# A change to a kernel

A Trainium2 kernel in raw Bass. Each change is traced through the code before it is run; then its result is given, and at the end why.

## The inputs

The reference program's inputs, by name, type and shape:

~~~text
L0_attn_x: float32 [32, 256, 128]
L0_attn_Wq: float32 [128, 128]
L0_attn_bq: float32 [128]
L0_attn_Wk: float32 [128, 128]
L0_attn_bk: float32 [128]
L0_attn_Wv: float32 [128, 128]
L0_attn_bv: float32 [128]
L0_attn_Wo: float32 [128, 128]
L0_attn_bo: float32 [128]
L0_attn_gamma: float32 [128]
L0_attn_beta: float32 [128]
L0_ffn_gate_w: float32 [8, 128]
L0_ffn_w_gate: float32 [8, 512, 128]
L0_ffn_w_up: float32 [8, 512, 128]
L0_ffn_w_down: float32 [8, 128, 512]
~~~

## The kernel

This version passes the check below. Parts that the changes do not touch are left out, as marked.

~~~python
import concourse.bass as bass
from concourse import mybir
from contextlib import ExitStack
B, S, D, H, E, I = 32, 256, 128, 16, 8, 512
DH = D // H
CAP = S // E * 2
P = 128
ST = S // P
IT = I // P
EPS = 1e-5
SCALE = float(DH) ** -0.5
# ... lines 12 to 19 stand in the diff
GB = 8
NG = B // GB
M = E // 2
def add(q, k):
    return q + k if k else q
def live(q, c):
    return not isinstance(q, int) or 0 <= 4 * q + c < B
def has_prior(q, c, n):
    return not isinstance(q, int) or 4 * q + c >= n
def batch(q, c, d):
    return add(q, (c + d) // 4), (c + d) % 4
def nth(q, c, k, m):
    return add(4 * k * q, k * c + m)
MISC = (("xnT", -3), ("logit", -3), ("OT", -1), ("onT", -1), ("Wo", -1), ("hT", 3), ("nmT", 1), ("QK", 3), ("V", 3))
def misc_use(q, c, name):
    if not isinstance(q, int):
        return add(4 * len(MISC) * q, len(MISC) * (c - LOOP0) + misc_use(0, LOOP0, name))
    s, n = 4 * q + c, 0
    for t in range(FIRST, s + 1):
        for use, d in MISC:
            if t == s and use == name:
                return n
            n += 0 <= t + d < B
    raise ValueError(name)
def build(nc, x, Wq, bq, Wk, bk, Wv, bv, Wo, bo, gamma, beta, gate, wg, wu, wd, pe_tab, out):
    F32, F32R, BF16, U32 = mybir.dt.float32, mybir.dt.float32r, mybir.dt.bfloat16, mybir.dt.uint32
    ALU, ACT, AX = mybir.AluOpType, mybir.ActivationFunctionType, mybir.AxisListType
    top = ExitStack()
    names = [0]
    def sem(name):
        return top.enter_context(nc.semaphore(name))
    def steps(eng, run):
        for s in range(FIRST, LOOP0):
            run(s // 4, s % 4)
        with eng.Fori(0, NLOOP) as g:
            for j in range(4):
                run(add(g, (LOOP0 + j) // 4), (LOOP0 + j) % 4)
        for s in range(LOOP0 + 4 * NLOOP, LAST + 1):
            run(s // 4, s % 4)
    with top:
        def sb(name, shape, dt=F32, ctx=top):
            return ctx.enter_context(nc.sbuf_tensor(name, shape, dt))
        def ps(name, shape, dt=F32, ctx=top):
            return ctx.enter_context(nc.psum_tensor(name, shape, dt))
        x1_dram = nc.dram_tensor("x1_scratch", (B, P, ST, D), F32, kind="Internal").ap()
        xn_dram = nc.dram_tensor("xn_scratch", (B, P, ST, D), F32, kind="Internal").ap()
        wg_sb = sb("wg_sb", [P, E, I])
        wu_sb = sb("wu_sb", [P, E, I])
        wd_sb = sb("wd_sb", [P, E, IT, D])
        ident = sb("ident", [P, P])
        identb = sb("identb", [P, P], BF16)
        logits = sb("logits", [P, ST, B, E])
        slot_token = sb("slot_token", [P, B, M])
        slot_gate = sb("slot_gate", [P, B, M])
# ... lines 74 to 79 stand in the diff
        with ExitStack() as actx:
            def sa(name, shape, dt=F32):
                return sb(name, shape, dt, actx)
            qks = sa("qks", [P, NB4, H, 2, S], BF16)
            qs, ks = qks[:, :, :, 0], qks[:, :, :, 1]
            vst = sa("vst", [P, NB4, ST, H, 32])
            probs = sa("probs", [P, 4, 4, S])
            h_bo = sa("h_bo", [P, NB4, ST, D])
            x_in = sa("x_in", [P, 2, ST, D])
            x_res = sa("x_res", [P, 2, ST, D])
            xn1 = sa("xn1", [P, ST, D])
            h = sa("h", [P, 2, ST, D])
            hT = sa("hT", [P, S])
            qk = sa("qk", [P, 2, S])
            qk_part = sa("qk_part", [P, 6, S], BF16)
            qk_rest = sa("qk_rest", [P, 2, S])
            nm = sa("nm", [P, 2, ST, H])
            nm_part = sa("nm_part", [P, ST, 3, H], BF16)
            nm_rest = sa("nm_rest", [P, ST, H])
            nmT = sa("nmT", [3 * H, S], BF16)
            o_aug = sa("o_aug", [P, 2, S])
            o_rec = sa("o_rec", [P, ST * H])
            o_norm = sa("o_norm", [P, ST, D])
            onT = sa("onT", [P, S])
            y = sa("y", [P, ST, D])
            z2 = sa("z2", [P, ST, D])
            z2g = sa("z2g", [P, ST, D])
            z2b = sa("z2b", [P, ST, D])
            z3 = sa("z3", [P, ST, D])
            x1 = sa("x1", [P, 2, ST, D])
            xn2 = sa("xn2", [P, 2, ST, D])
            xnT = sa("xnT", [P, S])
            stats = [sa(f"stats{n}", [P, ST, 6]) for n in range(4)]
            ks_f32 = ks.bitcast(F32)
# ... lines 114 to 132 left out
            spread = [sem(f"spread{n}") for n in range(NB4)]
            nm_spread = [sem(f"nm_spread{n}") for n in range(NB4)]
            x1_stored = [sem(f"x1_stored{n}") for n in range(2)]
            xn_stored = [sem(f"xn_stored{n}") for n in range(2)]
            misc_full, misc_free = sem("misc_full"), sem("misc_free")
            s_done, max_done = sem("s_done"), sem("max_done")
            st_done, exp_done, av_done = sem("st_done"), sem("exp_done"), sem("av_done")
            oaug_done, orec_done = sem("oaug_done"), sem("orec_done")
# ... lines 141 to 150 left out
            v_done = sem("v_done")
# ... lines 152 to 167 left out
            with nc.Block() as block:
                @block.sync
                def _(sp):
# ... lines 171 to 173 left out
                    for dst, src in ((bq_sb, bq), (bk_sb, bk), (bv_col, bv)):
                        sp.dma_start(dst[:], src.rearrange("(d a) -> d a", a=1)).then_inc(small_loaded, 16)
                    for dst, src in ((bo_sb, bo), (gam_sb, gamma), (bet_sb, beta)):
                        sp.dma_start(dst[:], src.rearrange("(a d) -> a d", a=1).broadcast_to([P, D])).then_inc(small_loaded, 16)
                    sp.dma_start(pe_sb[:], pe_tab.rearrange("(t p) d -> p t d", p=P)).then_inc(small_loaded, 16)
                    def run(q, c):
                        b4, c4 = batch(q, c, 4)
                        if live(b4, c4):
                            if has_prior(b4, c4, 2):
                                sp.wait_ge(norm_done[0], nth(b4, c4, 2, -2))
                            settled(sp)
                            sp.dma_start(x_in[:, c4 % 2], x_rows(x, b4, c4)).then_inc(x_loaded[c4 % 2], 16)
                        b, cc = batch(q, c, -1)
                        if live(b, cc):
                            if has_prior(b, cc, 2):
                                sp.wait_ge(x1_done, nth(b, cc, 1, -1))
                            settled(sp)
                            sp.dma_start(x_res[:, cc % 2], x_rows(x, b, cc)).then_inc(res_loaded[cc % 2], 16)
                        b, cc = batch(q, c, -2)
                        if live(b, cc):
                            sp.wait_ge(x1_done, nth(b, cc, 1, 1))
                            settled(sp)
                            sp.dma_start(scratch(x1_dram, b, cc), x1[:, cc % 2]).then_inc(x1_stored[cc % 2], 16)
                            sp.wait_ge(norm_done[3], nth(b, cc, 2, 2))
                            settled(sp)
                            sp.dma_start(scratch(xn_dram, b, cc), xn2[:, cc % 2]).then_inc(xn_stored[cc % 2], 16)
                        b, cc = batch(q, c, 1)
                        if live(b, cc):
                            sp.wait_ge(misc_free, add(misc_use(q, c, "nmT"), 1))
                            sp.dma_start(qs[MROW:MROW + 3, cc], nmT[:]).then_inc(nm_spread[cc], 16)
                        b, cc = batch(q, c, 3)
                        if live(b, cc):
                            if has_prior(b, cc, 4):
# ... lines 207 to 213 stand in the diff
                                    newest = max(qpart, kpart)
                                    sp.wait_ge((part0_done, part1_done, part2_done)[newest], nth(b, cc, 1, 1))
                                    settled(sp)
                                sp.dma_start(qks[n * DH:(n + 1) * DH, cc],
                                             qk_part[:, qpart:4 + kpart:3 + kpart - qpart]).then_inc(spread[cc], 16)
                    steps(sp, run)
                    for n in range(2):
                        sp.wait_ge(x1_stored[n], 16 * (B // 2))
                        sp.wait_ge(xn_stored[n], 16 * (B // 2))
                @block.gpsimd
                def _(pool):
# ... lines 225 to 235 stand in the diff
                        pool.tensor_tensor(out=pebo[:, t], in0=pe_sb[:, t], in1=bvo[:], op=ALU.add).then_inc(pebo_done, 1)
                    pool.wait_ge(pebo_done, ST)
                    def rsqrt(n, b, c):
                        if has_prior(b, c, 1):
                            pool.wait_ge(norm_done[n], nth(b, c, 2, 0))
                        pool.wait_ge(mv_done[n], nth(b, c, 2, 2))
                        settled(pool)
                        pool.tensor_scalar(out=veps[n][:], in0=mv[n][:, :, 1], scalar1=EPS, scalar2=None, op0=ALU.add
                                           ).then_inc(veps_done[n], 1)
                        if n in nmrstd:
                            pool.tensor_scalar(out=negmean[n][:], in0=mv[n][:, :, 0], scalar1=-1.0, scalar2=None, op0=ALU.mult
                                               ).then_inc(negmean_done[n], 1)
                        pool.wait_ge(veps_done[n], nth(b, c, 1, 1))
                        pool.tensor_tensor(out=rstd[n][:], in0=veps[n][:], in1=neghalf[:], op=ALU.pow
                                           ).then_inc(rstd_done[n], 1)
                        if n in nmrstd:
                            pool.wait_ge(negmean_done[n], nth(b, c, 1, 1))
                            pool.wait_ge(rstd_done[n], nth(b, c, 1, 1))
                            pool.tensor_tensor(out=nmrstd[n][:], in0=negmean[n][:], in1=rstd[n][:], op=ALU.mult
                                               ).then_inc(nmrstd_done[n], 1)
                    def run(q, c):
                        b2, c2 = batch(q, c, -2)
                        b3, c3 = batch(q, c, 3)
                        b1, c1 = batch(q, c, -1)
                        bm, cm = batch(q, c, 1)
                        if live(b3, c3):
                            rsqrt(0, b3, c3)
                        if live(b2, c2):
                            rsqrt(2, b2, c2)
                        if live(b3, c3):
                            pool.wait_ge(norm_done[0], nth(b3, c3, 2, 2))
                            if has_prior(b3, c3, 2):
                                pool.wait_ge(qk_done, nth(b3, c3, 1, -1))
                            pool.tensor_tensor(out=h[:, c3 % 2], in0=xn1[:], in1=pe_sb[:], op=ALU.add
                                               ).then_inc(h_done, 1)
                        if live(b2, c2):
                            pool.wait_ge(norm_done[2], nth(b2, c2, 2, 2))
                            pool.wait_ge(res_loaded[c2 % 2], add(32 * b2, 16 * (c2 // 2) + 16))
                            if has_prior(b2, c2, 2):
                                pool.wait_ge(x1_stored[c2 % 2], add(32 * b2, 16 * (c2 // 2)))
                                pool.wait_ge(norm_done[3], nth(b2, c2, 2, -2))
                            pool.tensor_tensor(out=x1[:, c2 % 2], in0=z3[:], in1=x_res[:, c2 % 2], op=ALU.add
                                               ).then_inc(x1_done, 1)
                        if live(bm, cm):
                            v = nm[:, cm % 2]
                            pool.wait_ge(max_done, nth(bm, cm, 16, 16))
                            if has_prior(bm, cm, 1):
                                pbm, pcm = batch(bm, cm, -1)
# ... lines 284 to 286 left out
                            pool.wait_ge(nm0_done, nth(bm, cm, 1, 1))
                            pool.tensor_tensor(out=nm_rest[:], in0=v, in1=nm_part[:, :, 0], op=ALU.subtract).then_inc(nmr_done, 1)
                            pool.wait_ge(nmr_done, nth(bm, cm, 1, 1))
                            settled(pool)
                            pool.tensor_copy(nm_part[:, :, 1], nm_rest[:]).then_inc(nm1_done, 1)
                            pool.wait_ge(nm1_done, nth(bm, cm, 1, 1))
                            pool.tensor_tensor(out=nm_part[:, :, 2], in0=nm_rest[:], in1=nm_part[:, :, 1],
                                               op=ALU.subtract).then_inc(nm2_done, 1)
                        if live(b2, c2):
                            rsqrt(3, b2, c2)
                        if live(b3, c3):
                            if has_prior(b3, c3, 4):
                                pool.wait_ge(misc_free, add(misc_use(q, c, "Wo"), 1))
                            pool.tensor_tensor(out=h_bo[:, c3], in0=xn1[:], in1=pebo[:], op=ALU.add
                                               ).then_inc(hbo_done, 1)
                        if live(b1, c1):
                            rsqrt(1, b1, c1)
# ... lines 304 to 307 left out
                        if live(b1, c1):
                            pool.wait_ge(norm_done[1], nth(b1, c1, 2, 2))
                            for t in range(ST):
                                pool.tensor_tensor(out=z2g[:, t], in0=z2[:, t], in1=gam_sb[:], op=ALU.mult).then_inc(gam_done, 1)
                            pool.wait_ge(gam_done, nth(b1, c1, 2, 2))
                            if has_prior(b1, c1, 1):
                                pool.wait_ge(norm_done[2], nth(b1, c1, 2, 0))
# ... lines 315 to 322 left out
                def _(act):
# ... lines 324 to 338 left out
                    def run(q, c):
                        b1, c1 = batch(q, c, -1)
                        b2, c2 = batch(q, c, -2)
                        b3, c3 = batch(q, c, 3)
                        br, cr = batch(q, c, -3)
                        if live(br, cr):
                            act.wait_ge(misc_full, add(misc_use(q, c, "xnT"), 1))
                            nc.scalar.copy(xnT[:], misc[:, 0:S]).then_inc(misc_free, 1)
                        slot(q, c, 0)
                        if live(b1, c1):
                            act.wait_ge(av_done, nth(b1, c1, 8, 8))
                            nc.scalar.copy(o_aug[:], ps_av[:]).then_inc(oaug_done, 1)
                        if live(br, cr):
                            act.wait_ge(misc_full, add(misc_use(q, c, "logit"), 1))
# ... lines 353 to 356 left out
                            nc.scalar.copy(dst, misc[:, 0:ST * E].rearrange("p (t b e) -> p t b e", b=1, e=E)
                                           ).then_inc(misc_free, 1)
# ... lines 359 to 364 left out
                        if live(b1, c1):
                            act.wait_ge(misc_full, add(misc_use(q, c, "onT"), 1))
                            nc.scalar.copy(onT[:], misc[:, 0:S]).then_inc(misc_free, 1)
                        slot(q, c, 3)
                        slot(q, c, 4)
                        if live(b3, c3):
                            act.wait_ge(misc_full, add(misc_use(q, c, "hT"), 1))
                            nc.scalar.copy(hT[:], misc[:, 0:S]).then_inc(misc_free, 1)
                        slot(q, c, 5)
                        if live(b2, c2):
                            if has_prior(b2, c2, 2):
                                act.wait_ge(xn_stored[c2 % 2], add(32 * b2, 16 * (c2 // 2)))
                            norm_apply(3, b2, c2, xn2[:, c2 % 2], x1[:, c2 % 2])
                        if live(b3, c3):
                            act.wait_ge(misc_full, add(misc_use(q, c, "QK"), 1))
                            if has_prior(b3, c3, 1):
                                pb, pc = batch(b3, c3, -1)
                                act.wait_ge(spread[pc], add(16 * NPROD * pb, 16 * NPROD))
                            else:
                                act.wait_ge(small_loaded, 16 * NSMALL)
                            for n, bias in enumerate((bq_sb, bk_sb)):
                                nc.scalar.activation(qk[:, n], misc[:, n * S:(n + 1) * S], ACT.Identity,
                                                     bias=bias[:]).then_inc((qk_done, misc_free)[n], 1)
                            act.wait_ge(misc_free, add(misc_use(q, c, "QK"), 1))
                            act.wait_ge(qk_done, nth(b3, c3, 1, 1))
                            nc.scalar.copy(qk_part[:, 0::3], qk[:]).then_inc(part0_done, 1)
                        slot(q, c, 6)
                        if live(b3, c3):
                            act.wait_ge(misc_full, add(misc_use(q, c, "V"), 1))
                            if has_prior(b3, c3, 4):
                                act.wait_ge(av_done, nth(b3, c3, 8, -24))
                            else:
                                act.wait_ge(v_done, 3)
                            vd = vst[:, c3].rearrange("p t (g s) c -> p t g (s c)", s=2)
                            src = misc[:, 0:S].rearrange("p (t g s c) -> p t g s c", t=ST, s=2, c=DH)
                            for s2 in range(2):
                                nc.scalar.copy(vd[:, :, :, 48 * s2:48 * s2 + DH], src[:, :, :, s2]).then_inc((v_done, misc_free)[s2], 1)
                        slot(q, c, 7)
                        if live(b3, c3):
                            act.wait_ge(rest_done, nth(b3, c3, 1, 1))
                            nc.scalar.copy(qk_part[:, 1::3], qk_rest[:]).then_inc(part1_done, 1)
# ... lines 406 to 416 stand in the diff
                    dve.wait_ge(v_done, 3)
                    dve.wait_ge(small_loaded, 16 * NSMALL)
                    dve.tensor_copy(bv_wide[:], bv_col[:].broadcast_to([P, D])).then_inc(bvo_done, 1)
                    dve.wait_ge(bvo_ps, 1)
                    dve.tensor_tensor(out=bvo[:], in0=misc[:, 0:D], in1=bo_sb[:], op=ALU.add).then_inc(bvo_done, 1)
                    heads16 = misc[:].rearrange("p (h c) -> p h c", c=16)
                    def norm_stats(n, b, c, src):
                        if has_prior(b, c, 1):
                            dve.wait_ge(mv_done[n], nth(b, c, 2, 0))
                        for t in range(ST):
                            dve.bn_stats(out=stats[n][:, t], in_=src[:, t]).then_inc(stats_done[n], 1)
                    def norm_aggr(n, b, c):
                        if has_prior(b, c, 1):
                            dve.wait_ge(norm_done[n], nth(b, c, 2, 0))
                        dve.wait_ge(stats_done[n], nth(b, c, 2, 2))
                        settled(dve)
                        for t in range(ST):
                            dve.bn_aggr(out=mv[n][:, t], in_=stats[n][:, t]).then_inc(mv_done[n], 1)
                    def norm_apply(n, b, c, dst, src):
                        dve.wait_ge(rstd_done[n], nth(b, c, 1, 1))
                        for t in range(ST):
                            dve.tensor_scalar(out=dst[:, t], in0=src[:, t], scalar1=mv[n][:, t, 0:1],
                                              scalar2=rstd[n][:, t:t + 1], op0=ALU.subtract, op1=ALU.mult
                                              ).then_inc(norm_done[n], 1)
                    def slot_max(q, c, k):
                        b, cc = batch(q, c, 1 if k < 8 else 2)
                        if not live(b, cc):
                            return
                        kk = (k + 8) % 16
                        t, hh = kk // 8, kk % 8 * 2
                        dve.wait_ge(s_done, nth(b, cc, 16, kk + 1))
                        dve.tensor_reduce(out=nm[:, cc % 2, t, hh:hh + 2], in_=ps_s[k % 2][:], axis=AX.X, op=ALU.max,
                                          negate=True).then_inc(max_done, 1)
                    def run(q, c):
                        bm, cm = batch(q, c, 1)
                        b1, c1 = batch(q, c, -1)
# ... lines 453 to 458 stand in the diff
                                    pb, pc = batch(bm, cm, -1)
                                    dve.wait_ge(nm_spread[pc], add(16 * pb, 16))
                                dve.tensor_copy(nmT[:], misc[0:3 * H, 0:S // 2].bitcast(BF16)).then_inc(misc_free, 1)
                            slot_max(q, c, k)
                            if k == 0 and live(b3, c3):
                                dve.wait_ge(x_loaded[c3 % 2], add(32 * b3, 16 * (c3 // 2) + 16))
                                norm_stats(0, b3, c3, x_in[:, c3 % 2])
                            if k == 0 and live(b2, c2):
                                dve.wait_ge(bet_done, nth(b2, c2, 2, 2))
                                norm_stats(2, b2, c2, z2b)
                            if k == 1 and live(b3, c3):
# ... lines 470 to 483 stand in the diff
                            if k == 6 and live(b2, c2):
                                dve.wait_ge(x1_done, nth(b2, c2, 1, 1))
                                norm_stats(3, b2, c2, x1[:, c2 % 2])
                            if k == 7 and live(b1, c1):
                                dve.wait_ge(misc_full, add(misc_use(q, c, "Wo"), 1))
                                dve.wait_ge(hbo_done, nth(b1, c1, 1, 1))
                                dve.tensor_tensor(out=y[:], in0=misc[:, 0:S].rearrange("p (t d) -> p t d", d=D),
                                                  in1=h_bo[:, c1], op=ALU.add).then_inc(misc_free, 1)
                            if k == 7 and live(b2, c2):
                                norm_aggr(3, b2, c2)
                            if k == 8 and live(b1, c1):
                                dve.wait_ge(misc_free, add(misc_use(q, c, "Wo"), 1))
                                norm_stats(1, b1, c1, y)
                            if k == 9 and live(b1, c1):
                                norm_aggr(1, b1, c1)
                            if k == 12 and live(b1, c1):
                                norm_apply(1, b1, c1, z2, y)
# ... lines 501 to 507 stand in the diff
                    pe.wait_ge(bvo_done, 2)
                    def slot_scores(q, c, k):
                        b, cc = batch(q, c, 1 if k < 8 else 2)
                        if not live(b, cc):
                            return
                        kk = (k + 8) % 16
                        t, hh = kk // 8, kk % 8 * 2
                        if kk == 0:
                            pe.wait_ge(spread[cc], add(16 * NPROD * b, 16 * NPROD))
                        if kk >= 2 or has_prior(b, cc, 1):
                            pe.wait_ge(max_done, nth(b, cc, 16, kk - 1))
                        for n in range(2):
                            last = nc.tensor.matmul(ps_s[k % 2][:, n], qs[0:MROW, cc, hh + n, t * P:(t + 1) * P],
                                                    ks[0:MROW, cc, hh + n, :], start=True, stop=True)
                        last.then_inc(s_done, 1)
                    def heads(u):
                        j, s2, kt = u // 4, u // 2 % 2, u % 2
                        return j, s2, kt, [8 * j + 2 * g + s2 for g in range(4)]
                    def slot_st(q, c, u):
                        if not live(q, c):
                            return
                        j, s2, kt, hs = heads(u)
                        if u == 0:
                            pe.wait_ge(nm_spread[c], add(16 * q, 16))
                        if u >= 2 or has_prior(q, c, 1):
                            pe.wait_ge(exp_done, nth(q, c, 8, u - 1))
                        for g, hd in enumerate(hs):
                            last = nc.tensor.matmul(ps_st[u % 2][:, g], ks[0:KROWS, c, hd, kt * P:(kt + 1) * P],
                                                    qs[0:KROWS, c, hd, :], start=True, stop=True)
                        last.then_inc(st_done, 1)
                    def slot_av(q, c, u):
                        if not live(q, c):
                            return
# ... lines 541 to 545 left out
                        for g, hd in enumerate(hs):
                            last = nc.tensor.matmul(ps_av[32 * g:32 * g + 32, j], vst[:, c, kt, hd], probs[:, u % 4, g],
                                                    start=(s2 == 0 and kt == 0), stop=(s2 == 1 and kt == 1))
                        last.then_inc(av_done, 1)
                    def free(q, c, name):
                        n = misc_use(q, c, name)
                        if not isinstance(n, int) or n > 0:
                            pe.wait_ge(misc_free, n)
                    def run(q, c):
                        bm, cm = batch(q, c, 1)
                        b1, c1 = batch(q, c, -1)
                        b2, c2 = batch(q, c, -2)
                        b3, c3 = batch(q, c, 3)
                        br, cr = batch(q, c, -3)
                        if live(br, cr):
# ... lines 561 to 564 left out
                            last.then_inc(misc_full, 1)
                        for k in range(16):
# ... lines 567 to 570 left out
                            if k % 2 == 0:
                                if u:
                                    slot_av(q, c, u - 1)
                                else:
                                    slot_av(b1, c1, 7)
                            if k == 1 and live(br, cr):
                                free(q, c, "logit")
                                for t in range(ST):
                                    last = nc.tensor.matmul(misc[:, t * E:(t + 1) * E], xnT[:, t * P:(t + 1) * P],
                                                            gate_sb[:], start=True, stop=True)
                                last.then_inc(misc_full, 1)
                            if k == 2 and live(b1, c1):
                                pe.wait_ge(oaug_done, nth(b1, c1, 1, 1))
                                free(q, c, "OT")
                                for t in range(ST):
                                    for j in range(2):
                                        last = nc.tensor.transpose(misc[:, (2 * t + j) * P:(2 * t + j + 1) * P],
                                                                   o_aug[:, j, t * P:(t + 1) * P], ident[:])
                                last.then_inc(misc_full, 1)
                            if k == 5 and live(b1, c1):
                                free(q, c, "onT")
                                for t in range(ST):
                                    last = nc.tensor.transpose(misc[:, t * P:(t + 1) * P], o_norm[:, t], ident[:])
                                last.then_inc(misc_full, 1)
                            if k == 6 and live(b1, c1):
                                free(q, c, "Wo")
                                for t in range(ST):
                                    last = nc.tensor.matmul(misc[:, t * D:(t + 1) * D], onT[:, t * P:(t + 1) * P], wo_sb[:],
                                                            start=True, stop=True)
                                last.then_inc(misc_full, 1)
                            if k == 8 and live(b3, c3):
                                pe.wait_ge(h_done, nth(b3, c3, 1, 1))
                                free(q, c, "hT")
# ... lines 604 to 610 stand in the diff
                                for t in range(ST):
                                    last = nc.tensor.transpose(misc[0:3 * H, t * P // 2:(t + 1) * P // 2].bitcast(BF16),
                                                               nm_part[:, t].rearrange("p a h -> p (a h)"), identb[:])
                                last.then_inc(misc_full, 1)
                            if k == 11 and live(b3, c3):
                                free(q, c, "QK")
                                for n, w in enumerate((wq_sb, wk_sb)):
                                    last = nc.tensor.matmul(misc[:, n * S:(n + 1) * S], w[:], hT[:], start=True, stop=True)
                                last.then_inc(misc_full, 1)
                            if k == 13 and live(b3, c3):
                                free(q, c, "V")
                                for t in range(ST):
                                    last = nc.tensor.matmul(misc[:, t * D:(t + 1) * D], hT[:, t * P:(t + 1) * P], wv_sb[:],
                                                            start=True, stop=True)
                                last.then_inc(misc_full, 1)
                    steps(pe, run)
        w_hi = [sb(f"w_hi{n}", [P, E, I], F32R) for n in range(2)]
        w_lo = [sb(f"w_lo{n}", [P, E, I], F32R) for n in range(2)]
        with ExitStack() as rctx:
            def sr(name, shape, dt=F32):
                return sb(name, shape, dt, rctx)
            R = B * E // P
            RB = B // R
            ex = sr("ex", [P, ST * B, E])
            aff = sr("aff", [P, ST, B, E])
            row = sr("row", [P, ST * B])
            rowr = sr("rowr", [P, ST * B])
            scan = sr("scan", [P, R, S])
            top_gate = sr("top_gate", [P, R, 2, CAP])
            top_idx = sr("top_idx", [P, R, CAP], U32)
            top_token = sr("top_token", [P, R, 2, CAP])
            ps_aff = ps("ps_aff", [P, R, S], F32, rctx)
            ps_top = ps("ps_top", [P, R, 2, P], F32, rctx)
# ... lines 644 to 647 left out
            with nc.Block() as block:
                @block.vector
                def _(dve):
# ... lines 651 to 656 left out
                    wide = lambda v: v[:].rearrange("p (n a) -> p n a", a=1).broadcast_to([P, ST * B, E])
# ... lines 658 to 661 left out
                    link(dve.reciprocal(rowr[:], row[:]))
                    link(dve.tensor_tensor(out=aff[:].rearrange("p t b e -> p (t b) e"), in0=ex[:], in1=wide(rowr), op=ALU.mult))
# ... lines 664 to 711 left out
        with ExitStack() as ectx:
# ... lines 713 to 770 left out
            with nc.Block() as block:
# ... lines 772 to 807 left out
                def _(pool):
# ... lines 809 to 812 left out
                    def rstd_of(g, b):
# ... lines 814 to 817 left out
                        pool.tensor_scalar(out=negm[:], in0=emv[:, b % 2, :, 0], scalar1=-1.0, scalar2=None, op0=ALU.mult).then_inc(negm_done, 1)
# ... lines 819 to 823 left out
                        pool.tensor_tensor(out=nmr[:, b % 2], in0=negm[:], in1=ers[:, b % 2], op=ALU.mult).then_inc(nmr_done, 1)
# ... lines 825 to 903 left out
                def _(dve):
# ... lines 905 to 911 left out
                                              op0=ALU.is_equal).then_inc(done, 1)
                    def pick_rows(g, b):
                        if not isinstance(g, int) or g > 0 or b >= 2:
                            dve.wait_ge(pickT_ps, val(GB, g, b - 1))
                        one_hot(pick[:, b % 2], tok_pick, b, pick_done)
                    def put_rows(g, b):
                        if b >= NBX:
                            dve.wait_ge(f_ps, val(GB, g, b - NBX + 1))
                        one_hot(put[:, b % NBX], tok_put, b, put_done)
                    def gathered_lo(g, b):
                        dve.wait_ge(glo_ps, val(GB, g, b + 1))
                        dve.tensor_copy(xeT_lo[:, :, b * CAP:(b + 1) * CAP], ps_u[b % 2][:].rearrange("p (e j) -> p e j", e=E)
                                        ).then_inc(xelo_done, 1)
                    def last_stats(g, b):
                        dve.wait_ge(emv_done, val(2 * GB, g, 2 * max(b - 1, 0) + 1))
                        dve.wait_ge(f_ps, val(GB, g, b + 1))
                        for t in range(ST):
                            dve.bn_stats(out=est[:, b % 2, t], in_=ps_f[b % 2][:, t]).then_inc(est_done, 1)
                    def last_aggr(g, b):
                        dve.wait_ge(est_done, val(2 * GB, g, 2 * b + 2))
                        dve.wait_ge(nmr_done, val(GB, g, max(b - 1, 0) + 1))
                        settled(dve)
                        for t in range(ST):
                            dve.bn_aggr(out=emv[:, b % 2, t], in_=est[:, b % 2, t]).then_inc(emv_done, 1)
                    def weighted(g, m):
                        dve.wait_ge(down_ps, val(M, g, m + 1))
                        dve.tensor_tensor(out=xe[:, m], in0=ps_d[:], in1=gat[:, :, m:m + 1].broadcast_to([P, GB, D]), op=ALU.mult
                                          ).then_inc(xe_done, 1)
                    def prologue():
                        dve.sem_inc(emv_done, 1)
                        dve.wait_ge(iota_done, 1)
                        copy_tokens(tok_pick, slot_token, 0, 1)
                        dve.wait_ge(tok_done, 1)
# ... lines 945 to 953 stand in the diff
                        dve.wait_ge(tok_done, val(3, g, 3))
                        for n in range(NU):
                            e, it = n // IT, n % IT
                            dve.wait_ge(silu_done, val(NU, g, n + 1))
                            dve.wait_ge(u_ps, val(NU, g, n + 1))
                            if e >= 2 and it == 0:
                                dve.wait_ge(down_ps, val(M, g, e // 2))
                            dve.tensor_tensor(out=hid[:, e % 2, it], in0=silu[:, n % 2], in1=ps_u[n % 2][:], op=ALU.mult
                                              ).then_inc(hid_done, 1)
                            if n % (2 * IT) == 3 and n > IT:
                                weighted(g, n // (2 * IT) - 1)
                            if n % (2 * IT) == 5:
                                put_rows(g, n // (2 * IT))
                            if n == NU - 4 and follows:
                                copy_tokens(tok_pick, slot_token, g + 1, 1)
                        if follows:
                            dve.wait_ge(tok_done, val(3, g, 4))
                            for b in range(2):
                                pick_rows(g + 1, b)
# ... lines 973 to 981 stand in the diff
                            last_aggr(g, b)
                    groups(dve, prologue, body)
                @block.tensor
                def _(pe):
                    def transpose_pick(g, b):
                        pe.wait_ge(pick_done, val(GB * M, g, M * (b + 1)))
                        if not isinstance(g, int) or g > 0 or b >= 2:
                            pe.wait_ge(pickT_done, val(GB, g, b - 1))
                        for t in range(ST):
                            for m in range(M):
                                last = nc.tensor.transpose(ps_pt[b % 2][:, t, m * P:(m + 1) * P],
                                                           pick[:, b % 2, m, t * P:(t + 1) * P], identb[:])
                        last.then_inc(pickT_ps, 1)
                    def gather(g, b):
                        pe.wait_ge(pickT_done, val(GB, g, b + 1))
                        pe.wait_ge(lo_done, val(GB, g, b + 1))
                        if not isinstance(g, int) or g > 0 or b >= 2:
                            pe.wait_ge(xehi_done, val(GB, g, b - 1))
                            pe.wait_ge(xelo_done, val(GB, g, b - 1))
                        for bank, part, done in ((ps_g, xn_hi, ghi_ps), (ps_u, xn_lo, glo_ps)):
                            for t in range(ST):
                                last = nc.tensor.matmul(bank[b % 2][:], part[:, b % 2, t], pickT[:, b % 2, t],
                                                        start=t == 0, stop=t == ST - 1)
                            last.then_inc(done, 1)
                    def gate_up(g, n):
                        e, it = n // IT, n % IT
                        if n >= 2:
                            pe.wait_ge(hid_done, val(NU, g, n - 1))
                        for k, (bank, done) in enumerate(((ps_g, g_ps), (ps_u, u_ps))):
                            hi, lo = (w[k][:, e, it * P:(it + 1) * P] for w in (w_hi, w_lo))
                            nc.tensor.matmul(bank[n % 2][:], hi, xeT_hi[:, e], start=True, stop=False)
                            nc.tensor.matmul(bank[n % 2][:], hi, xeT_lo[:, e], start=False, stop=False)
                            nc.tensor.matmul(bank[n % 2][:], lo, xeT_hi[:, e], start=False, stop=True).then_inc(done, 1)
# ... lines 1015 to 1063 left out
def kernel(**inputs):
# ... lines 1065 to 1069 left out
    def by_lane(w):
        return w.reshape(*w.shape[:-1], H, DH).swapaxes(-1, -2).reshape(w.shape)
# ... lines 1072 to 1090 left out
~~~

## The check

Each version is built for the chip and then run in the instruction-level simulator with its race detector on. The run must end, and the outputs must be finite and agree with the reference within bounds. A version can fail by a data race, a semaphore race, a deadlock, NaN or inf, wrong values, a read of memory that it has not written, or a refusal by the build. The simulator fills memory that was never written with NaN and refuses most reads of bytes that still belong to an earlier tile.

## Change 1, to the kernel above

~~~diff
--- before.py
+++ after.py
@@ -12,8 +12,10 @@
 QPART = (0, 0, 1, 1, 0, 2)
 KPART = (0, 1, 0, 1, 2, 0)
 NPROD = len(QPART)
-MROW = 96
+MROW = NPROD * DH
 KROWS = MROW + 3
+ONES = 32
+PAIR = 1 + 0x3F80 / 2 ** 23
 NB4 = 4
 LOOP0, NLOOP = 4, 6
 FIRST, LAST = -3, B + 2
@@ -74,6 +76,7 @@
         neghalf = sb("neghalf", [P, ST])
         w_loaded = sem("w_loaded")
         consts = sem("consts")
+        ones_done = sem("ones_done")
         carried = sem("carried")
         def settled(eng):
             eng.sem_inc(carried, 1)
@@ -207,7 +210,7 @@
                                 sp.wait_ge(st_done, nth(b, cc, 8, -24))
                                 settled(sp)
                             else:
-                                sp.wait_ge(consts, 7)
+                                sp.wait_ge(ones_done, NB4)
                             newest = -1
                             for n, (qpart, kpart) in enumerate(zip(QPART, KPART)):
                                 if max(qpart, kpart) > newest:
@@ -225,11 +228,11 @@
                     pool.memset(ident[:], 0.0).then_inc(consts, 1)
                     pool.memset(identb[:], 0.0).then_inc(consts, 1)
                     pool.memset(neghalf[:], -0.5).then_inc(consts, 1)
-                    pool.memset(ks_f32, 0.0).then_inc(consts, 1)
-                    pool.wait_ge(consts, 5)
+                    pool.wait_ge(consts, 2)
                     for m in (ident, identb):
                         pool.affine_select(out=m[:], in_=m[:], compare_op=ALU.not_equal, fill=1.0, base=0,
                                            pattern=[[-1, P]], channel_multiplier=1).then_inc(consts, 1)
+                    pool.memset(vst[:], 0.0).then_inc(v_done, 1)
                     pool.wait_ge(small_loaded, 16 * NSMALL)
                     pool.wait_ge(bvo_done, 2)
                     for t in range(ST):
@@ -406,11 +409,9 @@
                     steps(act, run)
                 @block.vector
                 def _(dve):
-                    dve.memset(qs.bitcast(F32), 0.0).then_inc(consts, 1)
-                    dve.memset(vst[:], 0.0).then_inc(v_done, 1)
+                    for n in range(NB4):
+                        dve.memset(ks_f32[ONES:KROWS, n], PAIR).then_inc(ones_done, 1)
                     dve.wait_ge(v_done, 1)
-                    dve.wait_ge(consts, 7)
-                    dve.memset(ks[MROW:MROW + 3], 1.0).then_inc(consts, 1)
                     vs = vst[:].rearrange("p b t (g s) c -> p (b t g) s c", s=2)
                     dve.memset(vs[:, :, 0, DH:DH + 1], 1.0).then_inc(v_done, 1)
                     dve.memset(vs[:, :, 1, 16 + DH:16 + DH + 1], 1.0).then_inc(v_done, 1)
@@ -453,6 +454,13 @@
                         b2, c2 = batch(q, c, -2)
                         b3, c3 = batch(q, c, 3)
                         for k in range(16):
+                            if k == 3 and live(b1, c1):
+                                dve.wait_ge(misc_full, add(misc_use(q, c, "OT"), 1))
+                                dve.reciprocal(o_rec[:], heads16[:, :, DH]).then_inc(orec_done, 1)
+                                dve.wait_ge(orec_done, nth(b1, c1, 1, 1))
+                                dve.tensor_tensor(out=o_norm[:].rearrange("p t (h c) -> p (t h) c", c=DH), in0=heads16[:, :, 0:DH],
+                                                  in1=o_rec[:].rearrange("p (h a) -> p h a", a=1).broadcast_to([P, ST * H, DH]),
+                                                  op=ALU.mult).then_inc(misc_free, 1)
                             if k == 10 and live(bm, cm):
                                 dve.wait_ge(misc_full, add(misc_use(q, c, "nmT"), 1))
                                 if has_prior(bm, cm, 1):
@@ -470,14 +478,7 @@
                                 norm_aggr(0, b3, c3)
                             if k == 1 and live(b2, c2):
                                 norm_aggr(2, b2, c2)
-                            if k == 3 and live(b1, c1):
-                                dve.wait_ge(misc_full, add(misc_use(q, c, "OT"), 1))
-                                dve.reciprocal(o_rec[:], heads16[:, :, DH]).then_inc(orec_done, 1)
-                                dve.wait_ge(orec_done, nth(b1, c1, 1, 1))
-                                dve.tensor_tensor(out=o_norm[:].rearrange("p t (h c) -> p (t h) c", c=DH), in0=heads16[:, :, 0:DH],
-                                                  in1=o_rec[:].rearrange("p (h a) -> p h a", a=1).broadcast_to([P, ST * H, DH]),
-                                                  op=ALU.mult).then_inc(misc_free, 1)
-                            if k == 3 and live(b2, c2):
+                            if k == 4 and live(b2, c2):
                                 if has_prior(b2, c2, 1):
                                     dve.wait_ge(x1_done, nth(b2, c2, 1, 0))
                                 norm_apply(2, b2, c2, z3, z2b)
@@ -501,7 +502,7 @@
                     steps(dve, run)
                 @block.tensor
                 def _(pe):
-                    pe.wait_ge(consts, 8)
+                    pe.wait_ge(consts, 5)
                     pe.wait_ge(small_loaded, 16 * NSMALL)
                     pe.wait_ge(bvo_done, 1)
                     nc.tensor.matmul(misc[:, 0:D], bv_wide[:], wo_sb[:], start=True, stop=True).then_inc(bvo_ps, 1)
@@ -604,7 +605,7 @@
                                 for t in range(ST):
                                     last = nc.tensor.transpose(misc[:, t * P:(t + 1) * P], h[:, c3 % 2, t], ident[:])
                                 last.then_inc(misc_full, 1)
-                            if k == 10 and live(bm, cm):
+                            if k == 9 and live(bm, cm):
                                 pe.wait_ge(nm2_done, nth(bm, cm, 1, 1))
                                 free(q, c, "nmT")
                                 settled(pe)
@@ -945,9 +946,9 @@
                         for b in range(2):
                             pick_rows(0, b)
                         for b in range(GB):
-                            gathered_lo(0, b)
                             if b + 2 < GB:
                                 pick_rows(0, b + 2)
+                            gathered_lo(0, b)
                     def body(g, follows):
                         copy_tokens(tok_put, slot_token, g, 2)
                         copy_tokens(gat, slot_gate, g, 3)
@@ -973,9 +974,9 @@
                         weighted(g, M - 1)
                         for b in range(GB):
                             if follows:
-                                gathered_lo(g + 1, b)
                                 if b + 2 < GB:
                                     pick_rows(g + 1, b + 2)
+                                gathered_lo(g + 1, b)
                             last_stats(g, b)
                             if b + NBX < GB:
                                 put_rows(g, b + NBX)
~~~

### Trace

**Step 1. Hunks in order.**
1. `MROW` becomes `NPROD * DH` = 6·8 = 48 and `KROWS` becomes 51. `ONES` = 32 and `PAIR` are new.
2. New semaphore `ones_done`.
3. Sync: the first spreads wait `ones_done` ≥ `NB4` = 4 in place of `consts` ≥ 7.
4. Pool: the `ks_f32` memset goes, the `consts` wait drops from 5 to 2, and the `vst` memset arrives, incrementing `v_done`.
5. Vector: the `qs` and `vst` memsets and the `ks[MROW:MROW + 3]` memset go. Four memsets of `ks_f32[32:51, n]` arrive.
6. Vector: the OT block at k = 3 moves ahead of `slot_max`.
7. Vector: `norm_apply(2, ...)` moves from k = 3 to k = 4.
8. Tensor: `consts` wait 8 becomes 5.
9. Tensor: the nmT transposes move from k = 10 to k = 9.
10. Expert phase: `pick_rows(0, b + 2)` goes before `gathered_lo(0, b)`.
11. Expert phase, `body`: the same swap for g + 1.

**Step 2. Are all operand rows of the score matmuls written?** With zero fill gone, any unwritten row would be NaN. The spreads write `qks[n * DH:(n + 1) * DH, cc]` for n = 0..5, so rows 0..47, with both the q and the k half. `slot_scores` reads `qs[0:MROW]` and `ks[0:MROW]`, rows 0..47, after waiting for all `16 * NPROD` increments of `spread[cc]`. `slot_st` reads rows 0..50. On the q side, rows 48..50 come from the DMA into `qs[MROW:MROW + 3, cc]`, and `pe.wait_ge(nm_spread[c], ...)` covers it. The source `nmT` has 48 partitions × 256, and the destination is 3 × 16 × 256, so the counts match. On the k side, rows 48..50 come from `ks_f32[ONES:KROWS, n]`, n = 0..3, all heads and columns. The old rows 48..95 were zeros and added nothing to the sums, so dropping them keeps the values.

**Step 3. Does `PAIR` encode two bf16 ones?** 1.0 is 0x3F800000, and adding 0x3F80/2^23 sets the mantissa to 0x003F80, giving 0x3F803F80. The value is exact in fp32, and each 16-bit half is bf16 1.0. The write starts at partition 32 and covers 19 partitions, inside one quadrant. The 4-byte view starts at multiples of 256 bf16 elements, so it is aligned.

**Step 4. Memset against spread DMA on rows 32..47.** Both write there, so the memset must land first. Batches 0..3 are spread at steps −3..0, all Python integers. `has_prior(b, cc, 4)` is false for each, so each meets `sp.wait_ge(ones_done, NB4)`. All four increments come from Vector, and no fifth exists. Later batches overwrite only rows 0..47 and leave the ones alone. Does Tensor see rows 48..50 ordered? Vector memset → `ones_done` → Sync → spread DMA → `spread[cc]` → `slot_scores` at kk = 0, which precedes that batch's `slot_st` on Tensor. The chain holds.

For reuse, the nm DMA overwrites `qs` rows 48..50. Sync has already waited `st_done` with −24 for that slot at the spread, two steps earlier.

**Step 5. The `consts` counts.** Increments now: ident 1, identb 2, neghalf 3, two `affine_select` to 5. All are on Pool. The select needs ident and identb, and a wait of 2 is met by the first two. Could neghalf's increment stand in for identb's? The Trainium skill's GPSIMD page says that each core starts an instruction after its share of the previous one, and that completion needs all eight cores, so neghalf cannot complete before identb.

But the `consts` wait of 2 no longer covers neghalf, which Pool reads in `rsqrt` as `in1=neghalf[:]`. That same page warns that consecutive Pool instructions are no barrier. Following the chain: Tensor waits `consts` ≥ 5, which needs neghalf's increment, then its first matmul increments `bvo_ps`. Vector waits `bvo_ps` and makes the second `bvo_done`. Pool passes `pool.wait_ge(bvo_done, 2)` before any `rsqrt`. The read is ordered through three engines. Tensor's 5 also covers both identity selects.

**Step 6. `vst` and `v_done`, and the prologue cycle.** Pool's memset gives `v_done` 1. Vector waits ≥ 1, writes the two one-columns (2, 3), then waits 3. ScalarE's first V copies wait 3 before they add theirs. The order is sound. Does a cycle form? Pool reaches the memset having waited only on its own `consts`; Vector waits Pool; Tensor waits `consts` and `bvo_done` ≥ 1 from Vector; Pool then waits `bvo_done` 2. Nothing points back. Any waits on `consts` in omitted lines cannot be read here.

**Step 7. OT ahead of `slot_max(3)`.** Vector now blocks at k = 3 on `misc_full` for OT before reducing score 3. Does Tensor need that reduction to issue OT? OT is issued at Tensor's k = 2. `slot_scores` at k needs the reduction of k − 2, so k = 2 needs max 0, already done. OT's other waits are `oaug_done` (ScalarE, after `slot_av(b1, c1, 7)` at k = 0) and logit's `misc_free` (ScalarE). Neither needs Vector's k = 3. The lines that place `slot_scores` are partly omitted, but even one slot of lookahead would need only max 1. The internal wait `orec_done` moves with the block.

**Step 8. `norm_apply(2)` at k = 4.** Its consumer on Pool waits `norm_done[2]` for x1, and Vector's wait on `x1_done` stands at k = 6. So 4 precedes 6, and the producer `rstd_done[2]` needs aggregates from k = 1. The guard `x1_done` on `z3` moves with it. No cycle.

**Step 9. nmT at Tensor's k = 9.** The order of uses of `misc` must match `MISC`: hT at 8, nmT at 9, QK at 11, so it does. `nm2_done` needs Pool, which waits `max_done` 16 for batch s + 1; those maxima end at Vector's k = 7 (kk = 15). Scores for k = 7 were issued before Tensor's k = 9. Pool's earlier work that step needs `norm_done[0]`, `norm_done[2]` and x1 storage of an older batch, none from Tensor k ≥ 9. `free(nmT)` needs ScalarE's hT copy, which stands after `slot(q, c, 4)` and before slot 5; the st slot u = 4 belongs to k = 8. So the bank is free before the write, and Vector's copy at k = 10 still waits `misc_full`.

**Step 10. Expert swap.** `pick_rows(b + 2)` waits `pickT_ps` for transposes of b. Example b = 0: transposes of 0 need picks of 0, made earlier. Middle b = 3: Vector has done `gathered_lo` 0..2. A gather of 2 ahead of transposes 3 needs `xelo_done` ≥ 1, and even a gather of 4 needs 3, both met. The gather of b itself needs pickT of b, hence transposes b first. At b = 6 and 7 no pick remains. In `body` the same counts apply, offset by g + 1. The omitted tail gives Tensor's exact order, but transposes b cannot depend on `gathered_lo(b)` in it through the printed waits. Buffer `pick[:, b % 2]` is still guarded by `pickT_ps`.

**Step 11. Weighing.** No fault stands. The riskiest new access is the Pool read of `neghalf`, which the `consts` wait of 2 does not cover, closed by `pool.wait_ge(bvo_done, 2)` through Tensor's `consts` 5. Next is the ones rows, closed by `sp.wait_ge(ones_done, NB4)`. What remains uncertain is the omitted order of instructions on Tensor and ScalarE. The forecast is a pass.

Verdict before the run: it passes the check (chance of passing: 88 in 100).

### Result

The version passed the check.

## Why change 1 passed

A near version failed with a data race:

~~~text
RaceCondition: Serialization hazard (Pool instruction with Q7 core 2 writing SBUF partitions 32-47 then Pool instruction with Q7 core 0 writing SBUF partitions 32-47): the earlier instruction is Pool instruction #10 and engine Pool is only synchronized with Pool instructions through #6 when the current instruction issues; two Q7 cores both reading, or both writing, the same 16 SBUF partitions at the same time can corrupt data and hang the Pool engine (seen on trn2 hardware). Make the Pool engine wait for the earlier instruction's completion before it issues the current one.
Earlier instruction:
[cut]
~~~

From that version to this one:

~~~diff
--- before.py
+++ after.py
@@ -233,6 +233,5 @@
                         pool.affine_select(out=m[:], in_=m[:], compare_op=ALU.not_equal, fill=1.0, base=0,
                                            pattern=[[-1, P]], channel_multiplier=1).then_inc(consts, 1)
-                    for n in range(2, NB4):
-                        pool.memset(ks_f32[ONES:KROWS, n], PAIR).then_inc(ones_done, 1)
+                    pool.memset(vst[:], 0.0).then_inc(v_done, 1)
                     pool.wait_ge(small_loaded, 16 * NSMALL)
                     pool.wait_ge(bvo_done, 2)
@@ -411,8 +410,7 @@
                 @block.vector
                 def _(dve):
-                    dve.memset(vst[:], 0.0).then_inc(v_done, 1)
+                    for n in range(NB4):
+                        dve.memset(ks_f32[ONES:KROWS, n], PAIR).then_inc(ones_done, 1)
                     dve.wait_ge(v_done, 1)
-                    for n in range(2):
-                        dve.memset(ks_f32[ONES:KROWS, n], PAIR).then_inc(ones_done, 1)
                     vs = vst[:].rearrange("p b t (g s) c -> p (b t g) s c", s=2)
                     dve.memset(vs[:, :, 0, DH:DH + 1], 1.0).then_inc(v_done, 1)
@@ -949,7 +947,7 @@
                             pick_rows(0, b)
                         for b in range(GB):
-                            gathered_lo(0, b)
                             if b + 2 < GB:
                                 pick_rows(0, b + 2)
+                            gathered_lo(0, b)
                     def body(g, follows):
                         copy_tokens(tok_put, slot_token, g, 2)
@@ -977,7 +975,7 @@
                         for b in range(GB):
                             if follows:
-                                gathered_lo(g + 1, b)
                                 if b + 2 < GB:
                                     pick_rows(g + 1, b + 2)
+                                gathered_lo(g + 1, b)
                             last_stats(g, b)
                             if b + NBX < GB:
~~~

The delicate place is Pool's setup, where the `affine_select` calls still run with no wait after them. The near version's Pool then issued `pool.memset(ks_f32[ONES:KROWS, n], PAIR)` for n = 2 and 3, on partitions 32 to 50. Q7 cores are counted from the operand's start partition, so core 0 served 32–47 there. An instruction starting at partition 0 gives 32–47 to core 2.

The message reports that conflict: core 2 of Pool instruction #10, then core 0, both writing 32–47, with Pool synchronized only through #6. The earlier text is cut; #10 is likely an `affine_select` on `ident` or `identb`. The bytes need not overlap, because the rule, which comes from the message, is about partitions. The GPSIMD page of the Trainium skill adds that a core may start the next instruction while others still finish the last.

The passing version puts `pool.memset(vst[:], 0.0)` in that place. It starts at partition 0, so core 2 keeps 32–47 in both instructions. `for n in range(NB4): dve.memset(ks_f32[ONES:KROWS, n], PAIR)` puts all four offset writes on Vector, which has no Q7 cores. The kernel before the change was protected likewise: its Pool memset covered all of `ks_f32` from partition 0. The simulator pass does not settle the chip.

The trace in hindsight. The forecast was right. Steps 2 to 6 carried it: rows 0–47 written by the spreads, 48–50 by `nmT` and the ones, all ordered by `ones_done`, `spread` and `nm_spread`, and `neghalf` through `bvo_done`. The trace never asked which Q7 core serves which partitions. Step 3 noted the start at 32 only for Vector, and step 5 used consecutive Pool instructions only for data order, so the real risk stayed open. Step 9's list of Pool waits leaves out, among others, `qk_done`, `res_loaded` and `norm_done[3]`. Steps 7, 9 and 10 rested partly on left-out Tensor and ScalarE order. For the checker's run, the pass settles those doubts about a cycle.

To carry over. When a memset moves between engines, check on Pool whether its start partition differs from that of earlier unwaited Pool instructions, since then different Q7 cores can write the same 16 partitions even in different buffers.
